# A change to a kernel

A Trainium2 kernel in Tile for eight cores. Each change is traced through the code before it is run; then its result is given, and at the end why.

## The inputs

From the reference program:

~~~python
kernel_name = 'mk_xattn_seq_d1_seqx_r4_c0c116'
~~~

The reference program's inputs, by name, type and shape, before any split over the cores:

~~~text
x: bfloat16 [64, 256, 320]
ctx_2048: bfloat16 [64, 77, 512]
fside_Bx4x4_0: bfloat16 [64, 4, 4]
L0_xattn_w_q: bfloat16 [320, 320]
L0_xattn_w_k: bfloat16 [512, 320]
L0_xattn_w_v: bfloat16 [512, 320]
L0_xattn_w_k_ip: bfloat16 [512, 320]
L0_xattn_w_v_ip: bfloat16 [512, 320]
L0_xattn_w_out: bfloat16 [320, 320]
L0_xattn_b_out: bfloat16 [320]
~~~

## The kernel

This version passes the check below.

~~~python
import numpy as np
import ml_dtypes
from concourse import mybir
from concourse.libnrt import PhysicalAddress, get_dma_mask_from_physical, logical_to_physical_core_id
BF = mybir.dt.bfloat16
F32 = mybir.dt.float32
ALU = mybir.AluOpType
ACTF = mybir.ActivationFunctionType
SHIFT = 24.0
BIAS = -SHIFT
CORES = ("core_a", "core_b", "hbm")
NB = 8
ENG = mybir.EngineType
ARMS = 256
R_LO, R_HI = 1e-33, 1e32
def _phys(arm, rank):
    lg = arm.logical - arm.logical % 8 + rank
    return logical_to_physical_core_id(lg, arm.node_id_4, trn_type="TRN2")
def _route(arm, src_rank):
    return get_dma_mask_from_physical(_phys(arm, src_rank), _phys(arm, 0))
def input_shard_spec():
    return {
        "x": (CORES, None, None),
        "ctx_2048": (CORES, None, None),
        "fside_Bx4x4_0": (CORES, None, None),
    }
def _consts():
    p = np.arange(128)
    ident = np.eye(128)
    bm = (p[:, None] // 16 == np.arange(8)[None, :]).astype(np.float64)
    t = p % 16
    hsel = p[:, None] // 16 == (np.arange(20) % 8)[None, :]
    vm = np.stack([hsel & (t < 5)[:, None], hsel & ((t >= 5) & (t < 13))[:, None]], 1).reshape(128, 40)
    anym = np.zeros((128, 128))
    for r in range(32):
        anym[r, 32 + r // 4] = 1
    cb = np.concatenate([ident, bm, vm, anym], 1).astype(ml_dtypes.bfloat16)
    cf = np.zeros((128, 22), np.float32)
    cf[:, 0] = (p // 16) % 2 == 0
    cf[:, 1] = (p // 16) % 2 == 1
    cf[:, 2:18] = (np.arange(16) / 15.0).astype(np.float32)[None, :]
    cf[:, 18] = p < 64
    cf[:, 19] = p >= 64
    cf[:, 20] = np.where(t < 5, BIAS, 0.0)
    cb = np.concatenate([cb, cf.view(ml_dtypes.bfloat16)], 1)
    sel = np.zeros((64, 8, 128))
    for c in range(128):
        tt = c % 16
        for b in range(8):
            if 5 <= tt < 9:
                sel[32 + b, b, c] = -200
            elif 9 <= tt < 13:
                sel[4 * b + tt - 9, b, c] = -200
    ind = np.zeros((128, 13, 128))
    for pr in range(10):
        c, s = pr // 4, pr % 4
        tile = 2 * s + c if c < 2 else 8 + s
        for e in range(2):
            ind[[2 * pr + e, 64 + 2 * pr + e], tile, 64 * e : 64 * e + 64] = 1
    for c in range(3):
        for h in range(8 * c, min(20, 8 * c + 8)):
            r = 16 * (h - 8 * c)
            ind[[h, 64 + h], 10 + c, r : r + 5] = 1
            ind[[32 + h, 96 + h], 10 + c, r + 5 : r + 13] = 1
    bf = ml_dtypes.bfloat16
    return cb, sel.astype(bf).reshape(64, 1024), ind.astype(bf).reshape(128, 1664)
def kernel(tc, ins, outs):
    nc = tc.nc
    x_d, c_d, bb_d = ins["x"], ins["ctx_2048"], ins["fside_Bx4x4_0"]
    cb_np, sel_np, ind_np = _consts()
    NCB = cb_np.shape[1]
    cb_d = nc.inline_tensor(cb_np, "cst_bf")
    sel_d = nc.inline_tensor(sel_np, "cst_sel")
    ind_d = nc.inline_tensor(ind_np, "cst_ind")
    from contextlib import ExitStack
    with ExitStack() as st:
        P = st.enter_context(tc.sbuf_pool(name="pers", bufs=1))
        W2 = st.enter_context(tc.sbuf_pool(name="work2", bufs=2))
        PS = st.enter_context(tc.psum_pool(name="ps_s", bufs=3))
        PV = st.enter_context(tc.psum_pool(name="ps_v", bufs=3))
        PM = st.enter_context(tc.psum_pool(name="ps_m", bufs=2))
        cb = P.tile([128, NCB], BF, name="cb")
        sel = P.tile([128, 8, 128], BF, name="sel")
        ident = cb[:, 0:128]
        bm = cb[:, 128:136]
        vm = cb[:, 136:176].rearrange("p (y h) -> p y h", y=2)
        anym = cb[:, 176:304]
        cf = cb[:, 304:348].bitcast(F32)
        cxm = P.tile([128, 4, 512], BF, name="cxm")
        cxt = P.tile([128, 512], BF, name="cxt")
        wk = P.tile([128, 4, 384], BF, name="wk")
        wki = P.tile([128, 4, 384], BF, name="wki")
        wv = P.tile([128, 4, 320], BF, name="wv")
        wvi = P.tile([128, 4, 320], BF, name="wvi")
        wq = P.tile([128, 3, 384], BF, name="wq")
        wo = P.tile([128, 3, 320], BF, name="wo")
        xs = P.tile([128, NB, 2, 384], BF, name="xs")
        bb = P.tile([32, 4], BF, name="bb")
        cTt = P.tile([128, 4, 8, 16], BF, name="cTt")
        cTi = P.tile([128, 4, 8, 16], BF, name="cTi")
        vbf = P.tile([128, 2720], BF, name="vb")
        vb = vbf[:].rearrange("p (b h e d) -> p b h e d", b=8, h=10, e=2)
        vt = P.tile([128, 8, 2, 20, 17], BF, name="vt")
        warm = P.tile([128, 1], F32, name="warm")
        wz = P.tile([128, 256], BF, name="wz")
        obuf = [P.tile([128, 384], BF, name=f"ob{i}") for i in range(4)]
        qTs = [P.tile([128, 3, 256], BF, name=f"qT{i}") for i in range(2)]
        kt = P.tile([128, 3, 8, 8, 16], BF, name="kt")
        mk = P.tile([128, 256], BF, name="mk")
        wq_d, wo_d = ins["L0_xattn_w_q"], ins["L0_xattn_w_out"]
        kcn = "(c p) n -> p c n"
        xv = x_d.rearrange("b (p j) d -> p b j d", j=2)
        cxv = c_d.rearrange("(i e) k c -> e k i c", e=2)
        S, A = nc.sync, nc.scalar
        nc.vector.memset(wz[:], 0.0)
        nc.vector.memset(xs[:, 0, :, 320:384], 0.0)
        nc.vector.memset(warm[:], 0.0)
        nc.scalar.activation(warm[:], warm[:], ACTF.Exp)
        nc.vector.memset(cxt[96:128, :], 0.0)
        S.dma_start(out=cb[:], in_=cb_d[:, :])
        A.dma_start(out=xs[:, 0, :, 0:320], in_=xv[:, 0, :, :])
        nc.gpsimd.dma_start(out=bb[:], in_=bb_d.rearrange("b m c -> (b m) c"))
        S.dma_start(out=cxm[0:64, :, :], in_=cxv[0, 0:64, :, :])
        A.dma_start(out=cxm[64:128, :, :], in_=cxv[1, 0:64, :, :])
        S.dma_start(out=wk[:, :, 0:320], in_=ins["L0_xattn_w_k"].rearrange(kcn, p=128))
        A.dma_start(out=wq[:, 0:2, 0:320], in_=wq_d[0:256, :].rearrange(kcn, p=128))
        S.dma_start(out=wq[0:64, 2, 0:320], in_=wq_d[256:320, :])
        S.dma_start(out=cxt[0:104, :], in_=c_d[:, 64:77, :])
        S.dma_start(out=wki[:, :, 0:320], in_=ins["L0_xattn_w_k_ip"].rearrange(kcn, p=128))
        nc.vector.memset(mk[64:128, :], 0.0)
        nc.vector.memset(wk[:, :, 320:384], 0.0)
        nc.vector.memset(wq[:, :, 320:384], 0.0)
        nc.vector.memset(wq[64:128, 2, :], 0.0)
        nc.gpsimd.memset(cTt[:], 0.0)
        nc.gpsimd.memset(cTi[:], 0.0)
        for t in qTs:
            nc.gpsimd.memset(t[64:128, 2, :], 0.0)
        S.dma_start(out=sel[0:64, :, :], in_=sel_d.rearrange("p (b c) -> p b c", b=8))
        S.dma_start(out=wv[:], in_=ins["L0_xattn_w_v"].rearrange(kcn, p=128))
        S.dma_start(out=wvi[:], in_=ins["L0_xattn_w_v_ip"].rearrange(kcn, p=128))
        S.dma_start(out=xs[:, 1, :, 0:320], in_=xv[:, 1, :, :])
        S.dma_start(out=kt[64:128, 2, :, :, :], in_=sel_d.rearrange("p (b h t) -> p b h t", b=8, t=16))
        S.dma_start(out=wo[:, 0, :], in_=wo_d[0:128, :])
        S.dma_start(out=wo[0:32, 1, :], in_=wo_d[256:288, :])
        S.dma_start(out=wo[32:128, 1, :], in_=wo_d[128:224, :])
        S.dma_start(out=wo[0:32, 2, :], in_=wo_d[224:256, :])
        S.dma_start(out=wo[32:64, 2, :], in_=wo_d[288:320, :])
        for b in range(2, NB):
            S.dma_start(out=xs[:, b, :, 0:320], in_=xv[:, b, :, :])
        cT = P.tile([128, 4, 512], BF, name="cT")
        kb = P.tile([128, 3, 8, 2, 64], BF, name="kb")
        vts = P.tile([128, 320], BF, name="vts")
        kts = P.tile([128, 3, 8, 16], BF, name="kts")
        rep = P.tile([128, 8, 8, 16], BF, name="rep")
        def warm_pe(n):
            wp = PS.tile([128, 2, 256], F32, name="s")
            for _ in range(n):
                nc.tensor.matmul(wp[:, 0, :], lhsT=wz[:, 0:128], rhs=wz[:], start=True, stop=True)
        def ctx_t():
            for i in range(4):
                pool, nm = (PM, "m") if i < 2 else (PV, "v")
                tp = pool.tile([128, 4, 128], BF, name=nm)
                for c in range(4):
                    nc.tensor.transpose(tp[:, c, :], cxm[:, i, c * 128 : (c + 1) * 128], ident)
                if i % 2:
                    nc.scalar.copy(cT[:, :, i * 128 : (i + 1) * 128], tp[:])
                else:
                    nc.vector.tensor_copy(cT[:, :, i * 128 : (i + 1) * 128], tp[:])
        def tail_t():
            tp = PM.tile([128, 4, 128], BF, name="m")
            for c in range(4):
                nc.tensor.transpose(tp[:, c, :], cxt[:, c * 128 : (c + 1) * 128], ident)
            tpv = tp[:, :, 0:104].rearrange("p c (b t) -> p c b t", b=8)
            nc.vector.tensor_copy(cTt[:, :, :, 0:5], tpv[:, :, :, 0:5])
            nc.vector.tensor_copy(cTi[:, :, :, 5:13], tpv[:, :, :, 5:13])
        def k_main(c):
            kp = PV.tile([128, 512], F32, name="v")
            for k in range(4):
                nc.tensor.matmul(kp[:], lhsT=wk[:, k, c * 128 : (c + 1) * 128], rhs=cT[:, k, :], start=k == 0, stop=k == 3)
            kpv = kp[:].rearrange("p (b k) -> p b k", b=8)
            for e in range(2):
                if c == 1:
                    nc.vector.tensor_scalar(kb[:, c, :, e, :], kpv, cf[:, e : e + 1], None, ALU.mult)
                else:
                    nc.scalar.activation(kb[:, c, :, e, :], kpv, ACTF.Copy, scale=cf[:, e : e + 1])
        def k_tail(c):
            kp = PV.tile([128, 128], F32, name="v")
            for k in range(4):
                nc.tensor.matmul(kp[:], lhsT=wk[:, k, c * 128 : (c + 1) * 128], rhs=cTt[:, k, :, :].rearrange("p b t -> p (b t)"), start=k == 0, stop=False)
            for k in range(4):
                nc.tensor.matmul(kp[:], lhsT=wki[:, k, c * 128 : (c + 1) * 128], rhs=cTi[:, k, :, :].rearrange("p b t -> p (b t)"), start=False, stop=k == 3)
            n = 64 if c == 2 else 128
            nc.scalar.copy(kts[0:n, c, :, :], kp[0:n, :].rearrange("p (b t) -> p b t", b=8))
        def kt_stage(b):
            for n, c0, c1 in ((128, 0, 2), (64, 2, 3)):
                nc.gpsimd.tensor_tensor(
                    out=kt[0:n, c0:c1, b, :, :],
                    in0=kts[0:n, c0:c1, b, :].unsqueeze(2).to_broadcast([n, c1 - c0, 8, 16]),
                    in1=bm[0:n, :].unsqueeze(1).unsqueeze(3).to_broadcast([n, c1 - c0, 8, 16]),
                    op=ALU.mult,
                )
        def v_tail():
            vp = PM.tile([128, 320], F32, name="m")
            for k in range(4):
                nc.tensor.matmul(vp[:], lhsT=cTt[:, k, :, :].rearrange("p b t -> p (b t)"), rhs=wv[:, k, :], start=k == 0, stop=False)
            for k in range(4):
                nc.tensor.matmul(vp[:], lhsT=cTi[:, k, :, :].rearrange("p b t -> p (b t)"), rhs=wvi[:, k, :], start=False, stop=k == 3)
            nc.scalar.copy(vts[:], vp[:])
        wxy = P.tile([32, 4, 16], F32, name="wxy")
        bbf = P.tile([32, 4], F32, name="bbf")
        ins_t = P.tile([32, 256], BF, name="ins_t")
        def masks():
            V = nc.gpsimd
            V.tensor_copy(bbf[:], bb[:])
            grid = cf[0:32, 2:18]
            for a in range(2):
                V.tensor_scalar(wxy[:, a, :], grid, bbf[:, a : a + 1], None, ALU.is_ge)
                V.tensor_scalar(wxy[:, 2 + a, :], grid, bbf[:, 2 + a : 3 + a], None, ALU.is_le)
            V.tensor_tensor(wxy[:, 0:2, :], wxy[:, 0:2, :], wxy[:, 2:4, :], ALU.mult)
            V.tensor_tensor(
                out=ins_t[:].rearrange("p (j y x) -> p j y x", j=2, y=16),
                in0=wxy[:, 1, :].unsqueeze(1).unsqueeze(3).to_broadcast([32, 2, 16, 8]),
                in1=wxy[:, 0, :].rearrange("p (x j) -> p j x", j=2).unsqueeze(2).to_broadcast([32, 2, 16, 8]),
                op=ALU.mult,
            )
        def masks2():
            cp = PM.tile([128, 256], F32, name="m")
            nc.tensor.matmul(cp[:], lhsT=anym[0:32, :], rhs=ins_t[:], start=True, stop=True)
            nc.vector.tensor_scalar(mk[0:64, :], cp[0:64, :], 1.0, 200.0, ALU.min, ALU.mult)
            nc.vector.tensor_scalar(mk[0:32, :], ins_t[:], -200.0, 200.0, ALU.mult, ALU.add)
            for t in qTs:
                nc.vector.tensor_copy(t[64:128, 2, :], mk[0:64, :])
        def late_fill():
            nc.gpsimd.memset(wki[:, :, 320:384], 0.0)
            nc.gpsimd.memset(xs[:, 1:NB, :, 320:384], 0.0)
            nc.gpsimd.memset(sel[64:128, :, :], 0.0)
            nc.gpsimd.memset(wo[64:128, 2, :], 0.0)
            nc.gpsimd.memset(vbf[:].bitcast(mybir.dt.uint32), 0)
            for o in obuf:
                nc.gpsimd.memset(o[:, 321:384], 0.0)
                nc.gpsimd.memset(o[:, 320:321], 1.0)
        def ones():
            for e in range(2):
                nc.gpsimd.tensor_copy(
                    vb[:, :, :, e, 16],
                    cf[:, 18 + e : 19 + e].unsqueeze(2).to_broadcast([128, 8, 10]),
                )
            for y in range(2):
                nc.gpsimd.tensor_copy(vt[:, :, y, :, 16], vm[:, y, :].unsqueeze(1).to_broadcast([128, 8, 20]))
            nc.gpsimd.tensor_copy(rep[:], ident.rearrange("p (b t) -> p b t", b=8).unsqueeze(2).to_broadcast([128, 8, 8, 16]))
        def v_stage(b):
            vp = PM.tile([128, 512], F32, name="m")
            for e in range(2):
                for k in range(4):
                    nc.tensor.matmul(
                        vp[64 * e : 64 * e + 64, 0:160],
                        lhsT=cT[:, k, b * 64 : b * 64 + 64],
                        rhs=wv[:, k, :].rearrange("p (h e d) -> p h e d", e=2, d=16)[:, :, e, :],
                        start=k == 0, stop=k == 3)
            nc.tensor.matmul(vp[:, 160:480], lhsT=rep[:, b, :, :].rearrange("p h t -> p (h t)"), rhs=vts[:], start=True, stop=True)
            for e in range(2):
                nc.scalar.copy(
                    vb[64 * e : 64 * e + 64, b, :, e, 0:16],
                    vp[64 * e : 64 * e + 64, 0:160].rearrange("p (h d) -> p h d", d=16))
            vr = W2.tile([128, 320], BF, name="vr")
            nc.scalar.copy(vr[:], vp[:, 160:480])
            nc.gpsimd.tensor_tensor(
                out=vt[:, b, :, :, 0:16],
                in0=vr[:].rearrange("p (h d) -> p h d", d=16).unsqueeze(1).to_broadcast([128, 2, 20, 16]),
                in1=vm.unsqueeze(3).to_broadcast([128, 2, 20, 16]),
                op=ALU.mult)
        rz = P.tile([128, NB, 2, 2, 20], F32, name="rz")
        osb = P.tile([128, NB, 640], BF, name="osb")
        def a_stage(b):
            tp = PM.tile([128, 3, 256], BF, name="m")
            for j in range(2):
                for c in range(3):
                    nc.tensor.transpose(tp[:, c, j * 128 : (j + 1) * 128], xs[:, b, j, c * 128 : (c + 1) * 128], ident)
            xT = W2.tile([128, 3, 256], BF, name="xT")
            nc.vector.tensor_copy(xT[:], tp[:])
            return xT
        def q_stage(b, xT):
            qT = qTs[b % 2]
            def half(cs):
                qp = PM.tile([128, len(cs), 256], F32, name="m")
                for i, c in enumerate(cs):
                    for k in range(3):
                        nc.tensor.matmul(qp[:, i, :], lhsT=wq[:, k, c * 128 : (c + 1) * 128], rhs=xT[:, k, :], start=k == 0, stop=k == 2)
                n = 64 if cs[0] == 2 else 128
                nc.scalar.copy(qT[0:n, cs[0] : cs[0] + len(cs), :], qp[0:n, :, :])
                return qT
            half((0, 1))
            return lambda: half((2,))
        def pair(s_ap, b, qT, c, s):
            nc.tensor.matmul(
                s_ap, lhsT=kb[32 * s : 32 * s + 32, c, b, :, :].rearrange("p e k -> p (e k)"),
                rhs=qT[32 * s : 32 * s + 32, c, :], start=True, stop=True, tile_position=(32 * s, 0))
        def tail(s_ap, b, qT, c):
            nc.tensor.matmul(s_ap, lhsT=kt[:, c, b, :, :].rearrange("p h t -> p (h t)"), rhs=qT[:, c, :], start=True, stop=c == 2)
            if c < 2:
                nc.tensor.matmul(s_ap, lhsT=sel[:, b, :], rhs=mk[:], start=False, stop=True)
        def ex(o, i, bias=BIAS):
            nc.scalar.activation(o, i, ACTF.Exp, bias=bias, scale=0.25)
        def s_stage(b, qT, pt, g):
            if g < 2:
                sp = [PS.tile([128, 2, 256], F32, name="s") for _ in range(2)]
                for c in range(2):
                    for i in range(2):
                        pair(sp[i][:, c, :], b, qT, c, 2 * g + i)
                for i in range(2):
                    t = 4 * g + 2 * i
                    ex(pt[:, t : t + 2, :], sp[i][:])
            elif g == 2:
                sp = [PS.tile([128, 256], F32, name="s") for _ in range(2)]
                for i in range(2):
                    pair(sp[i][:], b, qT, 2, i)
                for i in range(2):
                    ex(pt[:, 8 + i, :], sp[i][:])
            else:
                for cs in ((0, 1), (2,)):
                    sp = PS.tile([128, len(cs), 256], F32, name="s")
                    for c in cs:
                        tail(sp[:, c - cs[0], :], b, qT, c)
                    ex(pt[:, 10 + cs[0] : 11 + cs[-1], :], sp[:], cf[:, 20:21])
        def pair_tile(p):
            c, s = p // 4, p % 4
            return 2 * s + c if c < 2 else 8 + s
        tail_tile = [10, 11, 12]
        def o_stage(b, pt, j):
            q = slice(j * 128, (j + 1) * 128)
            on = W2.tile([128, 2, 2, 10, 16], BF, name="on")
            for k in range(2):
                vps = PV.tile([128, 2, 170], F32, name="v")
                for i, p in enumerate([4 * k, 4 * k + 1, 4 * k + 2, 4 * k + 3, 8 + k]):
                    nc.tensor.matmul(
                        vps[:, 0, 34 * i : 34 * i + 34], lhsT=pt[:, pair_tile(p), q],
                        rhs=vb[:, b, p, :, :].rearrange("p e d -> p (e d)"),
                        start=i == 0, stop=False, skip_group_check=True)
                nc.tensor.matmul(
                    vps[:, :, 0:136], lhsT=pt[:, tail_tile[k], q],
                    rhs=vt[:, b, :, 8 * k : 8 * k + 8, :].rearrange("p y h d -> p y (h d)"),
                    start=False, stop=True, skip_group_check=True)
                nc.tensor.matmul(
                    vps[:, :, 136:170], lhsT=pt[:, 12, q],
                    rhs=vt[:, b, :, 16 + 2 * k : 18 + 2 * k, :].rearrange("p y h d -> p y (h d)"),
                    start=False, stop=True, skip_group_check=True)
                vv = vps[:].rearrange("p y (g d) -> p (y g) d", d=17)
                r = rz[:, b, j, k, :]
                nc.vector.reciprocal(r, vv[:, :, 16])
                nc.vector.tensor_tensor(out=on[:, k, :, :, :].rearrange("p y g d -> p (y g) d"), in0=vv[:, :, 0:16], in1=r.unsqueeze(2).to_broadcast([128, 20, 16]), op=ALU.mult)
            ob = obuf[(2 * b + j) % 4]
            nc.gpsimd.tensor_tensor(
                ob[:, 0:320].rearrange("p (k n) -> p k n", k=2),
                on[:, :, 0, :, :].rearrange("p k h d -> p k (h d)"),
                on[:, :, 1, :, :].rearrange("p k h d -> p k (h d)"), ALU.add)
            return ob
        bad = P.tile([128, NB, 80], BF, name="bad")
        badr = P.tile([128, 1], BF, name="badr")
        one = P.tile([128, 128], BF, name="one")
        flag = P.tile([128, 16], F32, name="flag")
        flags = P.tile([128, 8, 16], F32, name="flags")
        fmax = P.tile([128, 1], F32, name="fmax")
        fint = P.tile([128, 1], mybir.dt.int32, name="fint")
        nc.gpsimd.memset(one[:], 1.0)
        nc.gpsimd.memset(flag[:], 0.0)
        def check(b):
            r = rz[:, b, :, :, :].rearrange("p j k g -> p (j k g)")
            lim = W2.tile([128, 80], F32, name="lim")
            nc.gpsimd.tensor_scalar(lim[:], r, R_LO, R_HI, ALU.max, ALU.min)
            nc.gpsimd.tensor_tensor(bad[:, b, :], lim[:], r, ALU.subtract)
        def t_stage(obs):
            n = len(obs)
            tp = PM.tile([128, n, 3, 128], BF, name="m")
            for j in range(n):
                for c in range(3):
                    nc.tensor.transpose(tp[:, j, c, :], obs[j][:, c * 128 : (c + 1) * 128], ident)
            oT = W2.tile([128, n, 3, 128], BF, name="oT")
            nc.vector.tensor_copy(oT[:], tp[:])
            return [oT[:, j, :, :] for j in range(n)]
        def f_stage(b, oTs, j):
            fp = PV.tile([128, 320], F32, name="v") if j else PM.tile([128, 320], F32, name="m")
            for c in range(3):
                nc.tensor.matmul(fp[:], lhsT=oTs[j][:, c, :], rhs=wo[:, c, :], start=c == 0, stop=c == 2)
            nc.vector.tensor_tensor(osb[:, b, j * 320 : (j + 1) * 320], fp[:], xs[:, b, j, 0:320], ALU.add)
        CH = [(b, 0, 2) for b in range(NB - 1)] + [(NB - 1, 0, 1), (NB - 1, 1, 1)]
        recv = [P.tile([128, 7, n * 320], BF, name=f"recv{i}") for i, (_, _, n) in enumerate(CH)]
        out_v = outs[0].rearrange("(r b) (p j) d -> p r b (j d)", r=8, j=2)
        with tc.collective(replica_groups=[list(range(8))], shared_outs=[t[:] for t in recv] + [flags[:]], sems=len(CH) + 1) as cc:
            def send(i):
                b, j0, n = CH[i]
                for arm in tc.SwitchCoreId([ENG.Pool], n=ARMS):
                    rank = arm.logical % 8
                    if rank == 0:
                        if i == 0:
                            cc.wait_entry_barrier(synchronizes=[recv[0][:]])
                        continue
                    pa = PhysicalAddress.from_phys(_phys(arm, 0), node_id=arm.node_id_4)
                    cc.remote_dma(
                        recv[i][:, rank - 1, :], osb[:, b, j0 * 320 : (j0 + n) * 320],
                        remote_sem=cc.sems[i], pid=pa.pnc, routing_id=pa.rid, dma_engine_mask=_route(arm, rank))
            st_ = {}
            with tc.manual_schedule(engines={ENG.PE, ENG.Pool, ENG.DVE, ENG.Activation}):
                warm_pe(13)
                masks()
                xT = a_stage(0)
                warm_pe(4)
                ctx_t()
                warm_pe(5)
                late_fill()
                nc.sync.dma_start(out=wo[64:65, 2, :], in_=ins["L0_xattn_b_out"][:].unsqueeze(0))
                ones()
                k_main(0)
                k_main(1)
                masks2()
                st_[0] = (q_stage(0, xT)(), W2.tile([128, 13, 256], BF, name="pt"))
                oT = nxT = None
                obs = {}
                for i in range(NB):
                    qT, pt = st_[i]
                    s_stage(i, qT, pt, 0)
                    if i > 0 and i + 1 < NB:
                        q2 = q_stage(i + 1, nxT)
                        kt_stage(i + 1)
                    if i > 1:
                        oT = t_stage(obs[i - 2])
                    s_stage(i, qT, pt, 1)
                    if i == 0:
                        k_main(2)
                        tail_t()
                        nxT = a_stage(1)
                        for c in range(3):
                            k_tail(c)
                        kt_stage(0)
                    if i > 0:
                        ob0 = o_stage(i - 1, st_[i - 1][1], 0)
                    s_stage(i, qT, pt, 2)
                    if i > 1:
                        f_stage(i - 2, oT, 0)
                    if i > 0:
                        obs[i - 1] = (ob0, o_stage(i - 1, st_[i - 1][1], 1))
                    if i == 0:
                        v_tail()
                        q2 = q_stage(1, nxT)
                        kt_stage(1)
                    if i + 1 < NB:
                        st_[i + 1] = (q2(), W2.tile([128, 13, 256], BF, name="pt"))
                    s_stage(i, qT, pt, 3)
                    if i + 2 < NB:
                        nxT = a_stage(i + 2)
                    v_stage(i)
                    if i > 0:
                        check(i - 1)
                    if i > 1:
                        f_stage(i - 2, oT, 1)
                        send(i - 2)
                b = NB - 1
                oT = t_stage(obs[b - 1])
                ob0 = o_stage(b, st_[b][1], 0)
                f_stage(b - 1, oT, 0)
                ob1 = o_stage(b, st_[b][1], 1)
                f_stage(b - 1, oT, 1)
                send(b - 1)
                oT0 = t_stage((ob0,))
                f_stage(b, oT0, 0)
                send(b)
                oT1 = t_stage((ob1,))
                f_stage(b, oT0 + oT1, 1)
                send(b + 1)
                check(b)
                nc.vector.tensor_scalar(bad[:], bad[:], 0.0, None, ALU.not_equal)
                nc.vector.tensor_reduce(badr[:], bad[:].rearrange("p b g -> p (b g)"), axis=mybir.AxisListType.X, op=ALU.max)
                fp = PM.tile([128, 1], F32, name="m")
                nc.tensor.matmul(fp[:], lhsT=one[:], rhs=badr[:], start=True, stop=True)
                nc.vector.tensor_copy(flag[:, 0:1], fp[:])
            cc.remote_dma_broadcast_einops(flags[:], flag[:], remote_sem=cc.sems[len(CH)], repeat="R p f -> S p R f")
            for arm in tc.SwitchCoreId([ENG.Pool, ENG.SP], n=ARMS):
                if arm.logical % 8:
                    continue
                total = sum(bin(_route(arm, r)).count("1") for r in range(1, 8))
                for i, (b, j0, n) in enumerate(CH):
                    cc.wait_inc(cc.sems[i], total, acquire=[recv[i][:]])
                    f = slice(j0 * 320, (j0 + n) * 320)
                    nc.sync.dma_start(out=out_v[:, 0, b, f], in_=osb[:, b, f])
                    nc.sync.dma_start(out=out_v[:, 1:8, b, f], in_=recv[i][:])
            cc.wait_inc(cc.sems[len(CH)], 16, acquire=[flags[:]])
        nc.vector.tensor_reduce(fmax[:], flags[:].rearrange("p r f -> p (r f)"), axis=mybir.AxisListType.X, op=ALU.max)
        nc.vector.tensor_scalar(fint[:], fmax[:], 1.0, None, ALU.min)
        redo = nc.values_load(fint[0:1, 0:1], min_val=0, max_val=1)
        with tc.If(redo != 0):
            ind = P.tile([128, 13, 128], BF, name="ind")
            nc.sync.dma_start(out=ind[:], in_=ind_d.rearrange("p (t c) -> p t c", t=13))
            AX = mybir.AxisListType.X
            for b in range(NB):
                xT = a_stage(b)
                qT = q_stage(b, xT)()
                pt = W2.tile([128, 13, 256], BF, name="pt")
                mT = W2.tile([128, 256], BF, name="mT")
                for j in range(2):
                    q = slice(j * 128, (j + 1) * 128)
                    mx = W2.tile([128, 3, 24], F32, name="mx")
                    for p in range(10):
                        c, i = p // 4, p % 4
                        sp = PS.tile([128, 2, 64], F32, name="s")
                        rows = slice(32 * i, 32 * i + 32)
                        nc.tensor.matmul(
                            sp[:].rearrange("p e k -> p (e k)"), lhsT=qT[rows, c, q],
                            rhs=kb[rows, c, b, :, :].rearrange("p e k -> p (e k)"), start=True, stop=True, tile_position=(32 * i, 0))
                        nc.vector.tensor_reduce(mx[:, 0, 2 * p : 2 * p + 2], sp[:], axis=AX, op=ALU.max)
                    for c in range(3):
                        sp = PS.tile([128, 8, 16], F32, name="s")
                        so = sp[:].rearrange("p h t -> p (h t)")
                        nc.tensor.matmul(so, lhsT=qT[:, c, q], rhs=kt[:, c, b, :, :].rearrange("p h t -> p (h t)"), start=True, stop=c == 2)
                        if c < 2:
                            nc.tensor.matmul(so, lhsT=mk[:, q], rhs=sel[:, b, :], start=False, stop=True)
                        nc.vector.tensor_reduce(mx[:, 1, 8 * c : 8 * c + 8], sp[:, :, 0:5], axis=AX, op=ALU.max)
                        nc.vector.tensor_reduce(mx[:, 2, 8 * c : 8 * c + 8], sp[:, :, 5:13], axis=AX, op=ALU.max)
                    ng = W2.tile([128, 2, 2, 32], F32, name="ng")
                    nb = W2.tile([128, 2, 2, 32], BF, name="nb")
                    nc.vector.memset(ng[:], 0.0)
                    nc.vector.tensor_tensor(ng[:, 0, 0, 0:20], mx[:, 0, 0:20], mx[:, 1, 0:20], ALU.max)
                    nc.vector.tensor_copy(ng[:, 0, 1, 0:20], mx[:, 2, 0:20])
                    nc.vector.tensor_scalar(ng[:, 0, :, :], ng[:, 0, :, :], -1.0, None, ALU.mult)
                    nc.vector.tensor_copy(nb[:, 0, :, :], ng[:, 0, :, :])
                    nc.vector.tensor_tensor(nb[:, 1, :, :], ng[:, 0, :, :], nb[:, 0, :, :], ALU.subtract)
                    tp = PM.tile([128, 128], BF, name="m")
                    nc.tensor.transpose(tp[:], nb[:].rearrange("p l y h -> p (l y h)"), ident)
                    nc.vector.tensor_copy(mT[:, q], tp[:])
                for t in range(13):
                    sp = PS.tile([128, 256], F32, name="s")
                    if t < 10:
                        c, i = (t % 2, t // 2) if t < 8 else (2, t - 8)
                        rows = slice(32 * i, 32 * i + 32)
                        nc.tensor.matmul(
                            sp[:], lhsT=kb[rows, c, b, :, :].rearrange("p e k -> p (e k)"),
                            rhs=qT[rows, c, :], start=True, stop=False, tile_position=(32 * i, 0))
                    else:
                        c = t - 10
                        nc.tensor.matmul(sp[:], lhsT=kt[:, c, b, :, :].rearrange("p h t -> p (h t)"), rhs=qT[:, c, :], start=True, stop=False)
                        if c < 2:
                            nc.tensor.matmul(sp[:], lhsT=sel[:, b, :], rhs=mk[:], start=False, stop=False)
                    nc.tensor.matmul(sp[:], lhsT=ind[:, t, :], rhs=mT[:], start=False, stop=True)
                    ex(pt[:, t, :], sp[:], 0.0)
                oT = t_stage([o_stage(b, pt, j) for j in range(2)])
                for j in range(2):
                    f_stage(b, oT, j)
            with tc.collective(replica_groups=[list(range(8))], shared_outs=[t[:] for t in recv], sems=1) as cc:
                for arm in tc.SwitchCoreId([ENG.Pool, ENG.SP], n=ARMS):
                    rank = arm.logical % 8
                    if rank:
                        pa = PhysicalAddress.from_phys(_phys(arm, 0), node_id=arm.node_id_4)
                        for i, (b, j0, n) in enumerate(CH):
                            cc.remote_dma(
                                recv[i][:, rank - 1, :], osb[:, b, j0 * 320 : (j0 + n) * 320],
                                remote_sem=cc.sems[0], pid=pa.pnc, routing_id=pa.rid, dma_engine_mask=_route(arm, rank))
                        continue
                    total = sum(bin(_route(arm, r)).count("1") for r in range(1, 8))
                    cc.wait_entry_barrier(synchronizes=[recv[0][:]])
                    cc.wait_inc(cc.sems[0], total * len(CH), acquire=[t[:] for t in recv])
                    for i, (b, j0, n) in enumerate(CH):
                        f = slice(j0 * 320, (j0 + n) * 320)
                        nc.sync.dma_start(out=out_v[:, 0, b, f], in_=osb[:, b, f])
                        nc.sync.dma_start(out=out_v[:, 1:8, b, f], in_=recv[i][:])
~~~

## The check

Each version is built for the chip and then run in the instruction-level simulator with its race detector on. The run must end, and the outputs must be finite and agree with the reference within bounds. A version can fail by a data race, a semaphore race, a deadlock, NaN or inf, wrong values, a read of memory that it has not written, or a refusal by the build. The simulator fills memory that was never written with NaN and refuses most reads of bytes that still belong to an earlier tile. Tile gives a tile its slot at its first write; tiles of one tag take their slots in the order in which the code first writes them, while other ready work may be reordered; a deadlock over slots is found when the kernel is built.

## Change 1, to the kernel above

~~~diff
--- before.py
+++ after.py
@@ -6,7 +6,7 @@
 F32 = mybir.dt.float32
 ALU = mybir.AluOpType
 ACTF = mybir.ActivationFunctionType
-SHIFT = 24.0
+SHIFT = 36.0
 BIAS = -SHIFT
 CORES = ("core_a", "core_b", "hbm")
 NB = 8
~~~

### Trace

1. There is one hunk. `SHIFT = 24.0` becomes `SHIFT = 36.0`, so `BIAS = -SHIFT` becomes -36.0. `BIAS` is used in two places: `cf[:, 20] = np.where(t < 5, BIAS, 0.0)` in `_consts`, and the default argument of `ex(o, i, bias=BIAS)`. The data affected includes `cb` columns 304:348 (contents only), the `pt` tiles, `vps`, `rz` and the `lim` tiles. No shape, tag, bank, semaphore or index changes.

2. Does the new constant survive its route? `cf` is a float32 array that is appended by `cf.view(ml_dtypes.bfloat16)`: 22 fp32 become 44 bf16 columns, and the kernel reads `cb[:, 304:348].bitcast(F32)`. The bits are copied, not rounded, and -36.0 is exact in fp32 anyway. The load `S.dma_start(out=cb[:], in_=cb_d[:, :])` writes those bytes before any use of `cf`. The immediate path passes a Python float in the same position as before. It closes there.

3. Do all exponentials of one softmax carry the same shift? Text tokens are 64 in the pair tiles plus t = 0..4 in the tail tiles. Pair groups g = 0, 1, 2 call `ex(pt[:, t : t + 2, :], sp[i][:])` or `ex(pt[:, 8 + i, :], sp[i][:])` with the default, -36. The tail calls `ex(..., cf[:, 20:21])`, which is -36 for t < 5. A mixture of -24 and -36 would weigh tail tokens by e^12, but both come from the same `BIAS`. The common factor e^-36 cancels in numerator and denominator.

4. Is the image-prompt softmax disturbed? Its tokens are t = 5..12, with bias 0.0 before and after. `vm` separates the two sums: y = 0 takes t < 5, y = 1 takes 5 <= t < 13. A tail row with unshifted exp(s/4) meets an exact zero of `vt` in the other y, so 1 * 0 = 0 does not swamp a text sum near e^-36. Rows t = 13..15 have zero keys, from `nc.gpsimd.memset(cTt[:], 0.0)` and its twin, so they give exp(0) = 1 and also meet zeros.

5. Do pair tiles leak between heads at the smaller scale? `kb` is masked by `cf[:, e : e + 1]`, and `vb` is zeroed by `memset(vbf...)` and filled only for its own e in partitions 64e to 64e+63. Every contribution to a text column is either a properly shifted one or an exact zero. No unshifted residue exists, which settles it.

6. Does anything underflow? For a logit s/4 = 0, exp(-36) is about 2.3e-16; bf16 has fp32's exponent range, so it is normal. With 69 such tokens, Z is about 1.6e-14 and r about 6e13. The product with values is formed in fp32 PSUM, and `tensor_tensor(... r ...)` returns it to order one before bf16 rounding. A logit 20 below the largest one keeps its relative weight. Before the affine, scale 0.25 and bias go in as one fp32 fused multiply-add, as the Trainium skill's ScalarE page states, so a sum near -36 loses only about 2e-6 of relative accuracy.

7. Where does the fast path stop being valid? `check` clamps r to `R_LO, R_HI = 1e-33, 1e32`. r > 1e32 means Z < 1e-32, i.e. a log-sum-exp of logits below 36 - 73.7 = -37.7; with 24 it was -49.7. On the other side, r < 1e-33 means a log-sum-exp above about 112, formerly 100. So the window moves by 12. A text row over 69 keys must have every logit below about -38 to trip the low end, which is far from usual for drawn inputs; the high end is easier.

8. If a row trips anyway, is the answer still right? `bad` becomes nonzero, `flag` goes to all ranks, and `tc.If(redo != 0)` recomputes with `ex(pt[:, t, :], sp[:], 0.0)` and row maxima through `ind` and `mT`. That path never reads `BIAS`. An infinite r would need a log-sum-exp below roughly -52, more remote still. The input scale is not printed, which is the remaining uncertainty.

9. Ordering: no instruction is added or removed, so the slots of `pt`, `s`, `v`, `m`, the remote sends and `cc.wait_inc` totals are as they were.

10. Forecast: a pass. The riskiest point is the smaller text sum beside unshifted image-prompt terms and the range limit; exact zeros in `vt` close the first, and `R_HI` with 14 against 32 decades closes the second for ordinary logits. The residual risk is extreme scores producing a non-finite intermediate.

Verdict before the run: it passes the check (chance of passing: 94 in 100).

### Result

The version passed the check.

## Why change 1 passed

A near version produced NaN or inf:

~~~text
concourse.bass_interp.WorkerFailure: Worker process crashed during simulation: 1 (exit code 1), 2 (exit code 1), 3 (exit code 1), 4 (exit code 1), 5 (exit code 1), 6 (exit code 1), 7 (exit code 1), 8 (exit code 1)
Worker 1 raised bass_rust.NonfiniteError: dt.float32@s_325_set:[[512, 128], [1, 512]]_acted has 368 nonfinite elements, 0.5615234375%
(The other workers' errors are in this exception's `raised`, and on stderr.)
~~~

From that version to this one:

~~~diff
--- before.py
+++ after.py
@@ -7,5 +7,5 @@
 ALU = mybir.AluOpType
 ACTF = mybir.ActivationFunctionType
-SHIFT = -70.0
+SHIFT = 36.0
 BIAS = -SHIFT
 CORES = ("core_a", "core_b", "hbm")
~~~

The text softmax uses one fixed shift in place of a row maximum, so `SHIFT` must keep exp(s/4 + BIAS) and the sum's reciprocal finite, and that reciprocal inside the window if the fast path is to stand without the redo. The easiest breaks are overflow in `ex` and a text row whose sum is nearly zero. The line that keeps both away is `SHIFT = 36.0` with `BIAS = -SHIFT`: exp overflows fp32 and bf16 only above about 88.7, so a scaled text logit must exceed about 124.7; an image-prompt logit has bias 0.0 in both versions, so its limit stays at 88.7. A text row trips `R_HI` only if its log-sum-exp is under about -37.7, and then, as long as r is finite (a log-sum-exp above roughly -52), the redo, which calls `ex(pt[:, t, :], sp[:], 0.0)` after subtracting row maxima, takes over.

The near version's `SHIFT = -70.0` makes the bias +70, so a scaled text logit above about 18.7 overflows. Its message fits: 368 of 128 x 512 = 65536 elements is 0.5615 %, reported on an `s` tile's activation. 512 columns fit a pair tile of g < 2 or the tail's first two chunks; the message does not say which. The simulator stops there, before the redo could act. The common factor cancels because the pair tiles and `cf[:, 20]` share `BIAS`. The rule comes from the code's arithmetic; the message confirms the overflow.

On a chip. No chip run of this version is shown, and a pass in the simulator leaves that open.

The trace in hindsight. The forecast was right. Steps 3 and 7 decided it: one shift for all text tokens, and a window of about -37.7 to 112 for the log-sum-exp. The recount agrees: 22 fp32 are 44 columns, e^-36 is 2.3e-16, 69 of them give 1.6e-14, r about 6e13.

One phrase of step 6 is false: scale and bias do not go in "before the affine". They are the affine, one fused multiply-add ahead of the table lookup; its figure of 2e-6 stands, and the forecast does not turn on the slip. Step 7 tests only the limits on r; the exp overflow, at a scaled text logit of about 124.7, was not computed, though step 10 left a non-finite intermediate open. Steps 7 and 8 rested on a guess about the input scale, which is not printed. The result settles that no non-finite value stopped the run; it does not show whether the redo ran.

To carry over. When a fixed softmax shift changes, compute both ends: the logit at which exp overflows and the sum at which the reciprocal leaves its guard, and check that every token sharing one denominator takes the same shift.
